# A change to a kernel

A Trainium2 kernel in raw Bass. Each change is traced through the code before it is run; then its result is given, and at the end why.

## The inputs

From the reference program:

~~~python
kernel_name = 'mk_conv_seq_d1_conv_nchw128_1a1f66'
_drawn_inputs = setup_inputs
def setup_inputs(seed: int = 0):
    np.random.seed(seed)
    _w = jnp.asarray
    def _rec_inputs():
        import jax
        import jax.numpy as jnp
        _gk = jax.random.key(seed)
        x = -0.0003957 + 1 * jax.random.normal(jax.random.fold_in(_gk, 1), (32, 128, 56, 56), jnp.float32)
        return x
    x = _rec_inputs()
    def _L0_conv_setup():
        import jax, jax.numpy as jnp
        import numpy as np
        POOL_K = 8
        THRESH = 0.05
        EPS = 1e-05
        def _round_ste(x):
            return x + jax.lax.stop_gradient(jnp.round(x) - x)
        def _quant_act_uint(x, scale, bits):
            n = 2.0 ** bits - 1.0
            return jnp.clip(_round_ste(x / scale), 0.0, n) * scale
        def _quant_weight_per_oc(w, bits):
            n = 2.0 ** (bits - 1) - 1.0
            s = jnp.max(jnp.abs(w), axis=(1, 2, 3), keepdims=True) / n
            return jnp.clip(_round_ste(w / s), -n, n) * s
        def _conv(x, w):
            return jax.lax.conv_general_dilated(x, w, window_strides=(1, 1), padding=((1, 1), (1, 1)), dimension_numbers=('NCHW', 'OIHW', 'NCHW'))
        def _predictor_mask(x):
            B, C, H, W = x.shape
            pooled = x.reshape(B, C, H // POOL_K, POOL_K, W // POOL_K, POOL_K).mean(axis=(3, 5))
            m = pooled >= THRESH
            m = jnp.repeat(jnp.repeat(m, POOL_K, axis=2), POOL_K, axis=3)
            return jax.lax.stop_gradient(m)
        key = jax.random.key(seed)
        k1, k2, k3 = jax.random.split(key, 3)
        x = jax.random.normal(k1, (32, 128, 56, 56), jnp.float32)
        w_high = jax.random.normal(k2, (128, 128, 3, 3), jnp.float32) * 0.05
        w_low = jax.random.normal(k3, (128, 128, 3, 3), jnp.float32) * 0.05
        return {'x': x, 'w_high': w_high, 'w_low': w_low, 'act_scale_high': jnp.float32(0.02), 'act_scale_low': jnp.float32(0.04)}
    _L0_conv_all = _L0_conv_setup()
    _L0_conv_in = {k: v for k, v in _L0_conv_all.items() if k in ('w_high', 'w_low', 'act_scale_high', 'act_scale_low', )}
    del _L0_conv_all
    return {
        "x": x,
        "L0_conv_w_high": _L0_conv_in["w_high"],
        "L0_conv_w_low": _L0_conv_in["w_low"],
        "L0_conv_act_scale_high": _L0_conv_in["act_scale_high"],
        "L0_conv_act_scale_low": _L0_conv_in["act_scale_low"],
    }
def setup_inputs(seed=0):
    import zlib
    import numpy as np
    out = dict(_drawn_inputs(seed))
    spreads = {}
    factors = {}
    for name, (base, spread) in spreads.items():
        noise = np.random.default_rng([zlib.crc32(name.encode()), seed]).standard_normal(out[name].shape)
        drawn = base * np.exp(spread * noise) if base else spread * noise
        out[name] = jnp.asarray(drawn.astype(out[name].dtype))
    for name, factor in factors.items():
        out[name] = (out[name] * factor).astype(out[name].dtype)
    return out
~~~

## The kernel

This version passes the check below. Parts that the changes do not touch are left out, as marked.

~~~python
from contextlib import ExitStack
import concourse.bass as bass
from concourse import mybir
ALU = mybir.AluOpType
ACT = mybir.ActivationFunctionType
AX = mybir.AxisListType
F32 = mybir.dt.float32
F16 = mybir.dt.float16
I16 = mybir.dt.int16
POOL = 8
THRESH = 0.05
# ... lines 12 to 18 stand in the diff
    assert C == P and OC == P and H == 56 and W == 56 and B % 2 == 0 and B >= 6
    BY, BX = H // POOL, W // POOL
    HW = H * W
# ... lines 22 to 39 stand in the diff
    xd = x.rearrange("b c h w -> b c (h w)")
    yd = y.rearrange("b c h w -> b c (h w)")
    with ExitStack() as ctx:
        def sb(name, shape, dt):
            return ctx.enter_context(nc.sbuf_tensor(name, shape, dt))
        def sem(name):
            return ctx.enter_context(nc.semaphore(name))
        psum = ctx.enter_context(nc.psum_tensor("psum", [P, 8, 512], F32))
        BANK = [{"A": 4 * s, "B": 4 * s + 1, "T": 4 * s + 2,
# ... lines 49 to 67 stand in the diff
        wraw = {k: sb(f"wraw_{k}", [P, TAPS, C], F32) for k in "hl"}
        wint = {k: sb(f"wint_{k}", [P, TAPS, C], I16) for k in "hl"}
        wq = {k: sb(f"wq_{k}", [P, MATS, C], F16) for k in "hl"}
        wT = {k: sb(f"wT_{k}", [P, MATS, OC], F16) for k in "hl"}
# ... lines 72 to 78 stand in the diff
        neg_q_eps = {k: sb(f"neg_q_eps_{k}", [P, 1], F32) for k in "hl"}
        w_max = {k: sb(f"w_max_{k}", [P, 1], F32) for k in "hl"}
        w_scale = {k: sb(f"w_scale_{k}", [P, 1], F32) for k in "hl"}
        w_inv = {k: sb(f"w_inv_{k}", [P, 1], F32) for k in "hl"}
        ones = sb("ones", [P, 1], F16)
        one = sb("one", [P, 1], F32)
        out_scale = {k: sb(f"out_scale_{k}", [P, 1], F32) for k in "hl"}
        inv_high = sb("inv_high", [P, 1], F32)
        ratio = sb("ratio", [P, 1], F32)
        eps_sum = {k: sb(f"eps_sum_{k}", [P, 1], F32) for k in "hl"}
        bias_part = {k: sb(f"bias_part_{k}", [P, 1], F32) for k in "hl"}
        bias = sb("bias", [P, 1], F32)
        s_scales = sem("scales_loaded")
        s_w = {k: sem(f"w_loaded_{k}") for k in "hl"}
        s_ident = sem("ident_ready")
        s_chain = {e: sem(f"setup_chain_{e}") for e in ("vector", "gpsimd")}
        s_w_inv = {k: sem(f"w_inv_ready_{k}") for k in "hl"}
        s_act = sem("act_scales_ready")
        s_border = [sem(f"borders_ready{p}") for p in range(2)]
        s_w_sum = {k: sem(f"w_sum_ready_{k}") for k in "hl"}
        s_eps_sum = {k: sem(f"eps_sum_ready_{k}") for k in "hl"}
        s_out_scales = sem("out_scales_ready")
        s_ratio = sem("ratio_ready")
        s_bias = sem("bias_ready")
        s_wq = {k: sem(f"wq_ready_{k}") for k in "hl"}
        s_wt = {k: sem(f"w_transposed_{k}") for k in "hl"}
        s_wT = {k: sem(f"wT_ready_{k}") for k in "hl"}
        s_x_start = sem("x_start_loaded")
        s_x = [sem(f"x_loaded{p}") for p in range(2)]
        s_pooled = sem("x_pooled")
        s_chosen = sem("blocks_chosen")
        s_mask = {k: sem(f"mask_ready_{k}") for k in "hl"}
        s_round = {k: sem(f"rounded_ready_{k}") for k in "hl"}
        s_clip = {k: sem(f"clipped_ready_{k}") for k in "hl"}
        s_plane = {k: sem(f"plane_ready_{k}") for k in "hl"}
        s_diff = {k: sem(f"differences_ready_{k}") for k in "hl"}
        s_upper = sem("upper_ready")
        s_lower = sem("lower_ready")
        s_neg = sem("neg_out_scale_ready")
# ... lines 118 to 124 stand in the diff
        s_stored = [sem(f"y_stored{p}") for p in range(2)]
        block = ctx.enter_context(nc.Block())
        def rows(buf, at, stride, count):
            flat = buf[:, :]
            return bass.AP(flat.tensor, flat.offset + at, [list(flat.ap[0]), [stride, count], [1, W]])
# ... lines 130 to 142 stand in the diff
            return band in FAST and not first_image(n)
# ... lines 144 to 156 stand in the diff
        def setup_link(eng, name):
            count = [0]
            def link(ins):
                count[0] += 1
                ins.then_inc(s_chain[name], 1)
                eng.wait_ge(s_chain[name], count[0])
            return link
# ... lines 164 to 169 stand in the diff
            sp.dma_start(xbuf[0][:, cut:HW], xd[0, :, cut:HW]).then_inc(s_x[0], 16)
            sp.dma_start(xbuf[1][:, :], xd[1, :, :]).then_inc(s_x[1], 16)
            def value(n, v):
# ... lines 173 to 204 stand in the diff
        def _(pool):
            nc.gpsimd.memset(zero[:, :], 0.0).then_inc(s_ident, 1)
            nc.gpsimd.memset(ones[:, :], 1.0).then_inc(s_ident, 1)
# ... lines 208 to 213 left out
            def borders(p):
                for k in "lh":
# ... lines 216 to 218 left out
                    for part in (top, sides, bottom):
# ... lines 220 to 222 left out
                        nc.gpsimd.tensor_scalar(part, src, neg_q_eps[k][:, 0:1], 1.0, ALU.add, ALU.mult
                                                ).then_inc(s_border[p], 1)
                    closing = rowsum[k][p][:, PAIRS * PITCH:PAIRS * PITCH + 2]
                    nc.gpsimd.tensor_scalar(closing, zero[:, :].to_broadcast(list(closing.shape)),
                                            neg_q_eps[k][:, 0:1], 2.0, ALU.add, ALU.mult).then_inc(s_border[p], 1)
            link = setup_link(pool, "gpsimd")
# ... lines 229 to 235 stand in the diff
            for k in "lh":
                pool.wait_ge(s_eps_sum[k], 1)
                link(nc.gpsimd.tensor_tensor(bias_part[k][:, :], eps_sum[k][:, :], out_scale[k][:, :], ALU.mult))
            nc.gpsimd.tensor_tensor(bias[:, :], bias_part["h"][:, :], bias_part["l"][:, :], ALU.add
                                    ).then_inc(s_bias, 1)
        @block.tensor
        def _(pe):
            pe.wait_ge(s_ident, 5)
            def turn_weights(k, m):
                t0, t1 = TURNS[m]
                bank = psum[:, TURN_BANKS[k][m], :].bitcast(F16)
                for t in range(t0, t1):
                    last = nc.tensor.transpose(bank[:, (t - t0) * OC:(t - t0 + 1) * OC], wq[k][:, t, :], ident[:, :])
                last.then_inc(s_wt[k], 1)
            def sum_weights(k):
                pe.wait_ge(s_wT[k], 2)
                for t in range(TAPS):
# ... lines 253 to 307 stand in the diff
            def body(i, p, _):
                n = 2 * i + p
                if early(n):
                    pe.wait_ge(s_border[p], BORDERS)
                for pair in range(BANDS // 2):
                    if first_image(n) and pair == 0:
                        pe.wait_ge(s_wT["l"], 2)
                        low(n, p, 0)
                        pe.wait_ge(s_wq["h"], 3)
                        turn_weights("h", 0)
# ... lines 318 to 329 stand in the diff
                        if k == "l":
                            pe.wait_ge(s_eps_sum["l"], 1)
                        else:
                            pe.wait_ge(s_wT["l"], 3)
# ... lines 334 to 364 stand in the diff
                bank = psum[:, TURN_BANKS[k][m], :].bitcast(F16)
                nc.scalar.copy(wT[k][:, t0:t1, :], bank[:, 0:(t1 - t0) * OC].rearrange("p (t o) -> p t o", o=OC)
                               ).then_inc(s_wT[k], 1)
            act.wait_ge(s_ident, 4)
            nc.scalar.activation(warm[:, :], zero[:, :], ACT.Relu)
# ... lines 370 to 430 stand in the diff
            link = setup_link(dve, "vector")
            def act_scales():
# ... lines 433 to 439 stand in the diff
                    if k == "l":
                        link(last)
                    else:
                        last.then_inc(s_act, 1)
            def weights(k):
# ... lines 445 to 449 left out
                nc.vector.reciprocal(w_inv[k][:, :], w_scale[k][:, :]).then_inc(s_w_inv[k], 1)
# ... lines 451 to 456 left out
                for at, of in ((G21, 6), (G01, 0)):
                    nc.vector.tensor_tensor(wq[k][:, at:at + 3, :], wq[k][:, of:of + 3, :], wq[k][:, 3:6, :],
                                            ALU.subtract).then_inc(s_wq[k], 1)
            def fast_weights(k):
                dve.wait_ge(s_wq[k], 1)
                nc.vector.tensor_tensor(outer_taps[k][:, :, :], wq[k][:, 0:3, :], wq[k][:, 6:9, :], ALU.add
                                        ).then_inc(s_taps[k], 1)
                nc.vector.tensor_scalar(half_taps[k][:, :, :], wq[k][:, 3:6, :], 0.5, None, ALU.mult
                                        ).then_inc(s_taps[k], 1)
                dve.wait_ge(s_taps[k], 2)
                for at, op in ((GP, ALU.add), (GM, ALU.subtract)):
                    nc.vector.scalar_tensor_tensor(wq[k][:, at:at + 3, :], outer_taps[k][:, :, :], 0.5,
                                                   half_taps[k][:, :, :], ALU.mult, op).then_inc(s_wq[k], 1)
            def low_ratio():
                dve.wait_ge(s_out_scales, 2)
                link(nc.vector.reciprocal(inv_high[:, :], out_scale["h"][:, :]))
                nc.vector.tensor_tensor(ratio[:, :], out_scale["l"][:, :], inv_high[:, :], ALU.mult
# ... lines 474 to 630 stand in the diff
    import concourse.bacc as bacc
    from concourse.bass_utils import run_bass_kernel_spmd
# ... lines 633 to 644 stand in the diff
    y = nc.dram_tensor("y", (b, arrays["w_high"].shape[0], h, w), F32, kind="ExternalOutput").ap()
    conv_program(nc, *args, y)
    result = run_bass_kernel_spmd(nc, [arrays], core_ids=[0])
    return result.results[0]["y"]
~~~

## The check

Each version is built for the chip and then run in the instruction-level simulator with its race detector on. The run must end, and the outputs must be finite and agree with the reference within bounds. A version can fail by a data race, a semaphore race, a deadlock, NaN or inf, wrong values, a read of memory that it has not written, or a refusal by the build. The simulator fills memory that was never written with NaN and refuses most reads of bytes that still belong to an earlier tile.

## Change 1, to the kernel above

~~~diff
--- before.py
+++ after.py
@@ -12,7 +12,7 @@
 EPS = 1e-5
 TAPS = 9
 BITS = {"h": (8, 8), "l": (4, 4)}
-def conv_program(nc, x, w_high, w_low, scale_high, scale_low, y):
+def conv_program(nc, x, w_high, w_low, scales, y):
     B, C, H, W = x.shape
     OC = w_high.shape[0]
     P = 128
@@ -22,18 +22,17 @@
     PITCH = W + 2
     PLANE = (H + 2) * PITCH + 4
     PAIRS = H // 2
-    BANDS = 4
-    T_ROWS = PAIRS // BANDS
-    N = T_ROWS * W
-    assert N <= 512
+    BAND = ((0, 8), (8, 8), (16, 4), (20, 8))
+    BANDS = len(BAND)
+    N_MAX = 8 * W
+    assert N_MAX <= 512 and sum(count for _, count in BAND) == PAIRS
     SUMS = PAIRS * PITCH + 2
-    CUT = (0, 4, BY)
+    CUT = (0, 3, BY)
     PART = [(CUT[q], CUT[q + 1]) for q in range(2)]
     FAST = (3,)
     MATS = TAPS + 12
     G21, G01, GP, GM = TAPS, TAPS + 3, TAPS + 6, TAPS + 9
     FIRST_MATS = TAPS + 6
-    OUTER = 2 * T_ROWS * PITCH + 2
     INNER_PITCH = PITCH + 2
     BORDERS = 8
     TILES = 3
@@ -49,19 +48,19 @@
                  "M0": 4 * s, "M3": 4 * s + 1, "M1": 4 * s + 2, "M2": 4 * s + 3} for s in range(2)]
         xbuf = [sb(f"xbuf{p}", [P, HW], F32) for p in range(2)]
         ybuf = [sb(f"ybuf{p}", [P, HW], F32) for p in range(2)]
-        rounded = {k: sb(f"rounded_{k}", [P, HW], I16) for k in "hl"}
+        rounded = {k: [sb(f"rounded_{k}{p}", [P, HW], I16) for p in range(2)] for k in "hl"}
         clipped = {k: sb(f"clipped_{k}", [P, HW], F16) for k in "hl"}
         plane = {k: [sb(f"plane_{k}{p}", [P, PLANE], F16) for p in range(2)] for k in "hl"}
         rowsum = {k: [sb(f"rowsum_{k}{p}", [P, SUMS], F16) for p in range(2)] for k in "hl"}
-        outer = {k: {b: [sb(f"outer_{k}{b}{p}", [P, OUTER], F16) for p in range(2)] for b in FAST} for k in "hl"}
-        inner = {k: {b: [sb(f"inner_{k}{b}{p}", [P, T_ROWS * INNER_PITCH], F16) for p in range(2)] for b in FAST}
+        outer = {k: {b: [sb(f"outer_{k}{b}{p}", [P, 2 * BAND[b][1] * PITCH + 2], F16) for p in range(2)] for b in FAST} for k in "hl"}
+        inner = {k: {b: [sb(f"inner_{k}{b}{p}", [P, BAND[b][1] * INNER_PITCH], F16) for p in range(2)] for b in FAST}
                  for k in "hl"}
         pooled = sb("pooled", [P, BY * BX], F32)
         chosen = sb("chosen", [P, BY * BX], F16)
-        mask = {k: sb(f"mask_{k}", [P, BY, W], F16) for k in "hl"}
-        shared = [sb(f"shared{s}", [P, N], F32) for s in range(2)]
-        upper = sb("upper", [P, N], F32)
-        lower = sb("lower", [P, N], F32)
+        mask = {k: [sb(f"mask_{k}{p}", [P, BY, W], F16) for p in range(2)] for k in "hl"}
+        shared = [sb(f"shared{s}", [P, N_MAX], F32) for s in range(2)]
+        upper = sb("upper", [P, N_MAX], F32)
+        lower = sb("lower", [P, N_MAX], F32)
         outer_taps = {k: sb(f"outer_taps_{k}", [P, 3, C], F16) for k in "hl"}
         half_taps = {k: sb(f"half_taps_{k}", [P, 3, C], F16) for k in "hl"}
         neg_out_scale = sb("neg_out_scale", [P, 1], F32)
@@ -72,7 +71,8 @@
         ident = sb("ident", [P, P], F16)
         zero = sb("zero", [P, 1], F16)
         warm = sb("warm", [P, 1], F16)
-        act_scale = {k: sb(f"act_scale_{k}", [P, 1], F32) for k in "hl"}
+        act_scales_sb = sb("act_scales", [P, 2], F32)
+        act_scale = {k: act_scales_sb[:, j:j + 1] for j, k in enumerate("lh")}
         inv_act = {k: sb(f"inv_act_{k}", [P, 1], F32) for k in "hl"}
         eps_int = {k: sb(f"eps_int_{k}", [P, 1], I16) for k in "hl"}
         q_eps = {k: sb(f"q_eps_{k}", [P, 1], F32) for k in "hl"}
@@ -118,7 +118,9 @@
         s_taps = {k: sem(f"tap_sums_ready_{k}") for k in "hl"}
         s_rowsum = {k: sem(f"rowsum_ready_{k}") for k in "hl"}
         s_low = sem("low_product")
+        s_low_inner = sem("low_inner_products")
         s_scaled = sem("low_scaled")
+        s_scaled_inner = sem("low_inner_scaled")
         s_high = sem("high_product")
         s_shared = sem("shared_ready")
         s_out = sem("y_rows_ready")
@@ -130,13 +132,20 @@
         PRODUCTS = {"T": ((None, 3),), "A": ((0, 0), (2, G21)), "B": ((1, G01), (3, 6)),
                     "M1": ((None, GP),), "M2": (("d1-d2", GM),), "M0": (("d0-d2", 0),), "M3": (("d1-d3", 6),)}
         def moving(k, p, band, row, dx):
+            t0, count = BAND[band]
             if row == "d1-d2":
-                return rows(inner[k][band][p], 1 + dx, INNER_PITCH, T_ROWS)
+                return rows(inner[k][band][p], 1 + dx, INNER_PITCH, count)
             if row in ("d0-d2", "d1-d3"):
-                return rows(outer[k][band][p], (row == "d1-d3") * PITCH + 1 + dx, 2 * PITCH, T_ROWS)
+                return rows(outer[k][band][p], (row == "d1-d3") * PITCH + 1 + dx, 2 * PITCH, count)
             if row is None:
-                return rows(rowsum[k][p], band * T_ROWS * PITCH + 1 + dx, PITCH, T_ROWS)
-            return rows(plane[k][p], (2 * band * T_ROWS + row) * PITCH + 1 + dx, 2 * PITCH, T_ROWS)
+                return rows(rowsum[k][p], t0 * PITCH + 1 + dx, PITCH, count)
+            return rows(plane[k][p], (2 * t0 + row) * PITCH + 1 + dx, 2 * PITCH, count)
+        def columns(band):
+            return BAND[band][1] * W
+        def fast_index(n, band):
+            return len(FAST) * (n - 1) + FAST.index(band)
+        def prepared(n, q=1):
+            return n + 1 + q
         def first_image(n):
             return isinstance(n, int) and n == 0
         def fast(n, band):
@@ -144,13 +153,13 @@
         def early(n):
             return isinstance(n, int) and n < 2
         def over_images(eng, body):
-            body(0, 0, True)
-            body(0, 1, True)
+            body(0, 0, 2)
+            body(0, 1, 2)
             with eng.Fori(1, B // 2 - 1) as i:
-                body(i, 0, True)
-                body(i, 1, True)
-            body(B // 2 - 1, 0, True)
-            body(B // 2 - 1, 1, False)
+                body(i, 0, 2)
+                body(i, 1, 2)
+            body(B // 2 - 1, 0, 1)
+            body(B // 2 - 1, 1, 0)
         TURN_BANKS = {"l": (3, 7, 3), "h": (4, 5, 3)}
         TURNS = ((0, 8), (8, FIRST_MATS), (FIRST_MATS, MATS))
         w_sum = {"l": psum[:, 3, 0:1], "h": psum[:, 7, 0:1]}
@@ -164,6 +173,7 @@
         @block.sync
         def _(sp):
             cut = PART[0][1] * POOL * W
+            sp.dma_start(act_scales_sb[:, :], scales).then_inc(s_scales, 16)
             sp.dma_start(wraw["l"][:, :, :], w_low).then_inc(s_w["l"], 16)
             sp.dma_start(xbuf[0][:, 0:cut], xd[0, :, 0:cut]).then_inc(s_x_start, 16)
             sp.dma_start(wraw["h"][:, :, :], w_high).then_inc(s_w["h"], 16)
@@ -173,32 +183,34 @@
                 return v if isinstance(n, int) else sp.snap(v)
             def load_after(i, p):
                 n = 2 * i + p
-                sp.wait_ge(s_pooled, value(n, 2 * n + 2))
+                sp.wait_ge(s_pooled, value(n, prepared(n)))
                 sp.wait_ge(s_round["l"], value(n, 2 * n + 2))
                 sp.wait_ge(s_round["h"], value(n, 2 * n + 2))
                 sp.dma_start(xbuf[p][:, :], xd[bass.ds(2 * i + p + 2, 1), :, :].rearrange("b c n -> (b c) n")
                              ).then_inc(s_x[p], 16)
-            half = HW // 2
+            half = 2 * BAND[2][0] * W
+            PARTS = ((0, half), (half, HW))
             def store(i, p, part):
                 n = 2 * i + p
+                a, b = PARTS[part]
                 sp.wait_ge(s_out, 8 * n + 4 * part + 4)
-                sp.dma_start(yd[bass.ds(n, 1), :, part * half:(part + 1) * half].rearrange("b c n -> (b c) n"),
-                             ybuf[p][:, part * half:(part + 1) * half]).then_inc(s_stored[p], 16)
+                sp.dma_start(yd[bass.ds(n, 1), :, a:b].rearrange("b c n -> (b c) n"), ybuf[p][:, a:b]
+                             ).then_inc(s_stored[p], 16)
             load_after(0, 0)
+            load_after(0, 1)
             def step(i, p, load=True):
                 store(i, p, 0)
                 if load:
-                    load_after(i + p, 1 - p)
+                    load_after(i + 1, p)
                 store(i, p, 1)
             step(0, 0)
             step(0, 1)
             with sp.Fori(1, B // 2 - 2) as i:
                 step(i, 0)
                 step(i, 1)
-            step(B // 2 - 2, 0)
-            step(B // 2 - 2, 1, load=False)
-            step(B // 2 - 1, 0, load=False)
-            step(B // 2 - 1, 1, load=False)
+            for i in range(B // 2 - 2, B // 2):
+                step(i, 0, load=False)
+                step(i, 1, load=False)
             sp.wait_ge(s_stored[0], 32 * (B // 2))
             sp.wait_ge(s_stored[1], 32 * (B // 2))
         @block.gpsimd
@@ -229,7 +241,7 @@
             borders(0)
             for k in "lh":
                 pool.wait_ge(s_w_inv[k], 1)
-                nc.gpsimd.tensor_tensor(out_scale[k][:, :], w_scale[k][:, :], act_scale[k][:, :], ALU.mult
+                nc.gpsimd.tensor_tensor(out_scale[k][:, :], w_scale[k][:, :], act_scale[k], ALU.mult
                                         ).then_inc(s_out_scales, 1)
             borders(1)
             pool.wait_ge(s_out_scales, 2)
@@ -253,55 +265,59 @@
                     last = nc.tensor.matmul(w_sum[k], wT[k][:, t, :], ones[:, :], start=(t == 0), stop=(t == TAPS - 1))
                 last.then_inc(s_w_sum[k], 1)
             def products(k, p, band, tile):
-                out = psum[:, BANK[band % 2][tile], 0:N]
+                out = psum[:, BANK[band % 2][tile], 0:columns(band)]
                 parts = [(row, mat + dx, dx) for row, mat in PRODUCTS[tile] for dx in range(3)]
                 for j, (row, mat, dx) in enumerate(parts):
                     last = nc.tensor.matmul(out, wT[k][:, mat, :], moving(k, p, band, row, dx),
                                             start=(k == "l" and j == 0), stop=(j == len(parts) - 1),
                                             skip_group_check=True)
                 return last
+            def wait_prepared(signal, n, band):
+                if first_image(n):
+                    pe.wait_ge(signal, 1 if band == 0 else 2)
+                elif band == 0:
+                    pe.wait_ge(signal, prepared(n))
             def low(n, p, band):
                 g = BANDS * n + band
                 new = not (first_image(n) and band < 2)
+                wait_prepared(s_rowsum["l"], n, band)
+                if new:
+                    pe.wait_ge(s_shared, g - 1)
                 if fast(n, band):
                     if early(n):
                         pe.wait_ge(s_wT["l"], 3)
-                    pe.wait_ge(s_diff["l"], 2 * (len(FAST) * (n - 1) + FAST.index(band) + 1))
-                    pe.wait_ge(s_shared, g - 1)
+                    pe.wait_ge(s_diff["l"], 2 * fast_index(n, band) + 2)
                     products("l", p, band, "M1")
+                    products("l", p, band, "M2").then_inc(s_low_inner, 1)
                     pe.wait_ge(s_out, 2 * g - 3)
-                    products("l", p, band, "M2")
                     products("l", p, band, "M0")
                     pe.wait_ge(s_out, 2 * g - 2)
                     products("l", p, band, "M3").then_inc(s_low, 1)
-                    return
-                if band % 2 == 0:
-                    pe.wait_ge(s_rowsum["l"], 2 * n + band // 2 + 1)
-                if new:
-                    pe.wait_ge(s_shared, g - 1)
-                products("l", p, band, "T")
-                if new:
-                    pe.wait_ge(s_out, 2 * g - 3)
-                products("l", p, band, "A")
-                if new:
-                    pe.wait_ge(s_out, 2 * g - 2)
-                products("l", p, band, "B").then_inc(s_low, 1)
+                else:
+                    products("l", p, band, "T")
+                    if new:
+                        pe.wait_ge(s_out, 2 * g - 3)
+                    products("l", p, band, "A")
+                    if new:
+                        pe.wait_ge(s_out, 2 * g - 2)
+                    products("l", p, band, "B").then_inc(s_low, 1)
             def high(n, p, band):
                 g = BANDS * n + band
-                if band % 2 == 0:
-                    pe.wait_ge(s_rowsum["h"], 2 * n + band // 2 + 1)
-                pe.wait_ge(s_scaled, g + 1)
+                wait_prepared(s_rowsum["h"], n, band)
                 if fast(n, band):
                     if early(n):
                         pe.wait_ge(s_wT["h"], 3)
-                    pe.wait_ge(s_diff["h"], 2 * (len(FAST) * (n - 1) + FAST.index(band) + 1))
+                    pe.wait_ge(s_diff["h"], 2 * fast_index(n, band) + 2)
+                    pe.wait_ge(s_scaled_inner, fast_index(n, band) + 1)
                     products("h", p, band, "M1").then_inc(s_high, 1)
                     products("h", p, band, "M2")
+                    pe.wait_ge(s_scaled, g + 1)
                     products("h", p, band, "M0").then_inc(s_high, 1)
                     products("h", p, band, "M3").then_inc(s_high, 1)
-                    return
-                for tile in "TAB":
-                    products("h", p, band, tile).then_inc(s_high, 1)
+                else:
+                    pe.wait_ge(s_scaled, g + 1)
+                    for tile in "TAB":
+                        products("h", p, band, tile).then_inc(s_high, 1)
             pe.wait_ge(s_wq["l"], 3)
             turn_weights("l", 0)
             turn_weights("l", 1)
@@ -318,12 +334,14 @@
                         turn_weights("h", 1)
                         sum_weights("l")
                         sum_weights("h")
+                        high(n, p, 0)
                         low(n, p, 1)
+                        high(n, p, 1)
                     else:
                         low(n, p, 2 * pair)
                         low(n, p, 2 * pair + 1)
-                    high(n, p, 2 * pair)
-                    high(n, p, 2 * pair + 1)
+                        high(n, p, 2 * pair)
+                        high(n, p, 2 * pair + 1)
                     if first_image(n):
                         k = "lh"[pair]
                         pe.wait_ge(s_wq[k], 5)
@@ -334,31 +352,36 @@
                         turn_weights(k, 2)
             over_images(pe, body)
         def elements(q):
+            if q is None:
+                return slice(0, HW)
             return slice(PART[q][0] * POOL * W, PART[q][1] * POOL * W)
         @block.scalar
         def _(act):
-            for k, scale in (("l", scale_low), ("h", scale_high)):
-                act.dma_start(act_scale[k][:, :], scale.to_broadcast([P, 1])).then_inc(s_scales, 16)
             def quantise(k, i, p, q):
                 n = 2 * i + p
                 if first_image(n):
+                    part = elements(q)
                     if q == 0:
                         act.wait_ge(s_x_start, 16)
                     else:
                         act.wait_ge(s_x[p], 16)
                 else:
+                    part = slice(q * HW // 2, (q + 1) * HW // 2)
                     if q == 0:
                         act.wait_ge(s_x[p], 16 * i + 16)
-                    act.wait_ge(s_clip[k], 2 * n - 1 + q)
-                nc.scalar.activation(rounded[k][:, elements(q)], xbuf[p][:, elements(q)], ACT.Relu,
+                        if not early(n):
+                            act.wait_ge(s_clip[k], prepared(n - 2))
+                nc.scalar.activation(rounded[k][p][:, part], xbuf[p][:, part], ACT.Relu,
                                      scale=inv_act[k][:, 0:1]).then_inc(s_round[k], 1)
-            def masks(n, a0, a1):
+            def masks(n, p, q=None):
+                a0, a1 = (0, BY) if q is None else PART[q]
+                act.wait_ge(s_chosen, prepared(n, 1 if q is None else q))
                 for k, sign, offset in (("l", -1.0, one[:, 0:1]), ("h", 1.0, 0.0)):
-                    if not first_image(n):
-                        act.wait_ge(s_plane[k], 2 * n)
-                    nc.scalar.activation(mask[k][:, a0:a1, :].rearrange("p a (b x) -> p (a b) x", x=POOL),
+                    if not early(n):
+                        act.wait_ge(s_plane[k], prepared(n - 2))
+                    nc.scalar.activation(mask[k][p][:, a0:a1, :].rearrange("p a (b x) -> p (a b) x", x=POOL),
                                          chosen[:, a0 * BX:a1 * BX].unsqueeze(2).to_broadcast([P, (a1 - a0) * BX, POOL]),
-                                         ACT.Identity, scale=sign, bias=offset).then_inc(s_mask[k], a1 - a0)
+                                         ACT.Identity, scale=sign, bias=offset).then_inc(s_mask[k], 1)
             def turned_weights(k, m):
                 t0, t1 = TURNS[m]
                 act.wait_ge(s_wt[k], m + 1)
@@ -370,61 +393,83 @@
             act.wait_ge(s_act, 1)
             quantise("l", 0, 0, 0)
             quantise("h", 0, 0, 0)
-            act.wait_ge(s_chosen, 1)
-            masks(0, *PART[0])
-            for k in "lh":
-                turned_weights(k, 0)
-                turned_weights(k, 1)
+            masks(0, 0, 0)
+            for m in range(2):
+                turned_weights("l", m)
             quantise("l", 0, 0, 1)
             quantise("h", 0, 0, 1)
-            act.wait_ge(s_chosen, 2)
-            masks(0, *PART[1])
+            for m in range(2):
+                turned_weights("h", m)
+            def scale_banks(bank, count, band):
+                banks = psum[:, bank:bank + count, 0:columns(band)]
+                return nc.scalar.activation(banks, banks, ACT.Identity, scale=ratio[:, 0:1])
             def low_scaled(n, band):
                 g = BANDS * n + band
+                first = BANK[band % 2]["A"]
                 if first_image(n) and band == 0:
                     act.wait_ge(s_ratio, 1)
-                act.wait_ge(s_low, g + 1)
-                tiles = TILES + fast(n, band)
-                banks = psum[:, 4 * (band % 2):4 * (band % 2) + tiles, 0:N]
-                nc.scalar.activation(banks, banks, ACT.Identity, scale=ratio[:, 0:1]).then_inc(s_scaled, 1)
+                if fast(n, band):
+                    act.wait_ge(s_low_inner, fast_index(n, band) + 1)
+                    scale_banks(first + 2, 2, band).then_inc(s_scaled_inner, 1)
+                    act.wait_ge(s_low, g + 1)
+                    scale_banks(first, 2, band).then_inc(s_scaled, 1)
+                else:
+                    act.wait_ge(s_low, g + 1)
+                    scale_banks(first, 3, band).then_inc(s_scaled, 1)
             def shared_tile(n, band):
                 g = BANDS * n + band
                 if first_image(n) and band == 0:
                     act.wait_ge(s_bias, 1)
                 act.wait_ge(s_high, TILES * g + 1)
-                nc.scalar.activation(shared[band % 2][:, :], psum[:, BANK[band % 2]["T"], 0:N], ACT.Identity,
-                                     bias=bias[:, 0:1], scale=out_scale["h"][:, 0:1]).then_inc(s_shared, 1)
-            def body(i, p, after):
+                nc.scalar.activation(shared[band % 2][:, 0:columns(band)], psum[:, BANK[band % 2]["T"], 0:columns(band)],
+                                     ACT.Identity, bias=bias[:, 0:1], scale=out_scale["h"][:, 0:1]
+                                     ).then_inc(s_shared, 1)
+            def body(i, p, ahead):
                 n = 2 * i + p
-                ahead = (i + p, 1 - p)
-                if after:
-                    quantise("l", *ahead, 0)
-                low_scaled(n, 0)
                 if first_image(n):
+                    low_scaled(n, 0)
                     for k in "lh":
                         act.wait_ge(s_w_sum[k], 1)
                         nc.scalar.activation(eps_sum[k][:, :], w_sum[k], ACT.Identity, scale=q_eps[k][:, 0:1]
                                              ).then_inc(s_eps_sum[k], 1)
-                if after:
-                    quantise("l", *ahead, 1)
+                    masks(0, 0, 1)
+                    shared_tile(n, 0)
+                    quantise("l", 0, 1, 0)
+                    quantise("l", 0, 1, 1)
+                    low_scaled(n, 1)
+                    quantise("h", 0, 1, 0)
+                    shared_tile(n, 1)
+                    quantise("h", 0, 1, 1)
+                    turned_weights("l", 2)
+                    masks(1, 1)
+                    for q in range(2):
+                        quantise("l", 1, 0, q)
+                    low_scaled(n, 2)
+                    low_scaled(n, 3)
+                    shared_tile(n, 2)
+                    shared_tile(n, 3)
+                    for q in range(2):
+                        quantise("h", 1, 0, q)
+                    turned_weights("h", 2)
+                    return
+                if ahead > 0:
+                    masks(n + 1, 1 - p)
+                if ahead > 1:
+                    quantise("l", i + 1, p, 0)
+                low_scaled(n, 0)
+                if ahead > 1:
+                    quantise("l", i + 1, p, 1)
                 low_scaled(n, 1)
                 shared_tile(n, 0)
-                if after:
-                    quantise("h", *ahead, 0)
+                if ahead > 1:
+                    quantise("h", i + 1, p, 0)
                 shared_tile(n, 1)
-                if first_image(n):
-                    turned_weights("l", 2)
-                if after:
-                    quantise("h", *ahead, 1)
+                if ahead > 1:
+                    quantise("h", i + 1, p, 1)
                 low_scaled(n, 2)
-                if after:
-                    act.wait_ge(s_chosen, n + 3)
-                    masks(n + 1, 0, BY)
                 low_scaled(n, 3)
                 shared_tile(n, 2)
                 shared_tile(n, 3)
-                if first_image(n):
-                    turned_weights("h", 2)
             over_images(act, body)
         @block.vector
         def _(dve):
@@ -433,7 +478,7 @@
                 dve.wait_ge(s_scales, 32)
                 for k in "lh":
                     top = 2.0 ** BITS[k][0] - 1.0
-                    link(nc.vector.reciprocal(inv_act[k][:, :], act_scale[k][:, :]))
+                    link(nc.vector.reciprocal(inv_act[k][:, :], act_scale[k]))
                     link(nc.vector.tensor_scalar(eps_int[k][:, :], inv_act[k][:, :], EPS, 0.0, ALU.mult, ALU.max))
                     link(nc.vector.tensor_scalar(q_eps[k][:, :], eps_int[k][:, :], top, None, ALU.min))
                     last = nc.vector.tensor_scalar(neg_q_eps[k][:, :], q_eps[k][:, :], -1.0, None, ALU.mult)
@@ -474,157 +519,169 @@
                                         ).then_inc(s_ratio, 1)
                 nc.vector.tensor_scalar(neg_out_scale[:, :], out_scale["h"][:, :], -1.0, None, ALU.mult
                                         ).then_inc(s_neg, 1)
-            def pool_part(i, p, q):
+            def pool_blocks(i, p, q=None):
                 n = 2 * i + p
-                a0, a1 = PART[q]
+                a0, a1 = (0, BY) if q is None else PART[q]
                 if first_image(n) and q == 0:
                     dve.wait_ge(s_x_start, 16)
-                elif first_image(n) or q == 0:
+                else:
                     dve.wait_ge(s_x[p], 16 * i + 16)
                 nc.vector.tensor_reduce(
                     pooled[:, a0 * BX:a1 * BX].rearrange("p (a b) -> p a b", b=BX),
                     xbuf[p][:, elements(q)].rearrange("p (a y b x) -> p a b y x", y=POOL, b=BX, x=POOL),
                     AX.XY, ALU.add).then_inc(s_pooled, 1)
-            def choose(n, a0, a1, pooled_parts):
-                dve.wait_ge(s_pooled, pooled_parts)
+            def choose(n, q=None):
+                a0, a1 = (0, BY) if q is None else PART[q]
+                dve.wait_ge(s_pooled, prepared(n, 1 if q is None else q))
                 if not first_image(n):
                     for k in "hl":
-                        dve.wait_ge(s_mask[k], BY * n)
+                        dve.wait_ge(s_mask[k], prepared(n - 1))
                 nc.vector.tensor_scalar(chosen[:, a0 * BX:a1 * BX], pooled[:, a0 * BX:a1 * BX], 1.0 / POOL ** 2, THRESH,
                                         ALU.mult, ALU.is_ge).then_inc(s_chosen, 1)
-            def clip(k, n, q):
-                dve.wait_ge(s_round[k], 2 * n + q + 1)
-                nc.vector.tensor_scalar(clipped[k][:, elements(q)], rounded[k][:, elements(q)],
+            def clip(k, n, p, q=None):
+                dve.wait_ge(s_round[k], 2 * n + 2 if q is None else q + 1)
+                nc.vector.tensor_scalar(clipped[k][:, elements(q)], rounded[k][p][:, elements(q)],
                                         2.0 ** BITS[k][0] - 1.0, q_eps[k][:, 0:1], ALU.min, ALU.subtract
                                         ).then_inc(s_clip[k], 1)
-            def apply_mask(k, n, p, q):
-                a0, a1 = PART[q]
-                dve.wait_ge(s_clip[k], 2 * n + q + 1)
-                dve.wait_ge(s_mask[k], BY * n + (a1 if first_image(n) else BY))
+            def apply_mask(k, n, p, q=None):
+                a0, a1 = (0, BY) if q is None else PART[q]
+                dve.wait_ge(s_clip[k], prepared(n, 1 if q is None else q))
+                dve.wait_ge(s_mask[k], prepared(n, 1 if q is None else q))
                 if not early(n):
                     dve.wait_ge(s_high, TILES * BANDS * (n - 1))
                 nc.vector.tensor_tensor(
                     rows(plane[k][p], (a0 * POOL + 1) * PITCH + 2, PITCH, (a1 - a0) * POOL
                          ).rearrange("p (a y) w -> p a y w", y=POOL),
                     clipped[k][:, elements(q)].rearrange("p (a y w) -> p a y w", y=POOL, w=W),
-                    mask[k][:, a0:a1, :].unsqueeze(2).to_broadcast([P, a1 - a0, POOL, W]),
+                    mask[k][p][:, a0:a1, :].unsqueeze(2).to_broadcast([P, a1 - a0, POOL, W]),
                     ALU.mult).then_inc(s_plane[k], 1)
-            def row_sums(k, n, p, q):
-                t0, t1 = PART[q][0] * POOL // 2, PART[q][1] * POOL // 2
+            def row_sums(k, n, p, q=None):
+                a0, a1 = (0, BY) if q is None else PART[q]
+                t0, t1 = a0 * POOL // 2, a1 * POOL // 2
                 if early(n):
                     dve.wait_ge(s_border[p], BORDERS)
-                dve.wait_ge(s_plane[k], 2 * n + q + 1)
+                dve.wait_ge(s_plane[k], prepared(n, 1 if q is None else q))
                 flat = plane[k][p][:, :]
                 def source(r):
                     return bass.AP(flat.tensor, flat.offset + (2 * t0 + r) * PITCH,
                                    [list(flat.ap[0]), [2 * PITCH, t1 - t0], [1, PITCH]])
                 nc.vector.tensor_tensor(rowsum[k][p][:, t0 * PITCH:t1 * PITCH].rearrange("p (t w) -> p t w", w=PITCH),
                                         source(1), source(2), ALU.add).then_inc(s_rowsum[k], 1)
-            def differences(k, n, p):
+            def differences(k, n, p, band):
                 if early(n):
                     dve.wait_ge(s_border[p], BORDERS)
-                dve.wait_ge(s_plane[k], 2 * n + 2)
+                dve.wait_ge(s_plane[k], prepared(n))
                 flat = plane[k][p][:, :]
-                for band in FAST:
-                    r0 = 2 * band * T_ROWS
-                    at = r0 * PITCH
-                    nc.vector.tensor_tensor(outer[k][band][p][:, :], flat[:, at:at + OUTER],
-                                            flat[:, at + 2 * PITCH:at + 2 * PITCH + OUTER], ALU.subtract
-                                            ).then_inc(s_diff[k], 1)
-                    d1, d2 = (bass.AP(flat.tensor, flat.offset + (r0 + r) * PITCH,
-                                      [list(flat.ap[0]), [2 * PITCH, T_ROWS], [1, INNER_PITCH]]) for r in (1, 2))
-                    nc.vector.tensor_tensor(inner[k][band][p][:, :].rearrange("p (t w) -> p t w", w=INNER_PITCH),
-                                            d1, d2, ALU.subtract).then_inc(s_diff[k], 1)
+                t0, count = BAND[band]
+                at, size = 2 * t0 * PITCH, 2 * count * PITCH + 2
+                nc.vector.tensor_tensor(outer[k][band][p][:, :], flat[:, at:at + size],
+                                        flat[:, at + 2 * PITCH:at + 2 * PITCH + size], ALU.subtract
+                                        ).then_inc(s_diff[k], 1)
+                d1, d2 = (bass.AP(flat.tensor, flat.offset + (2 * t0 + r) * PITCH,
+                                  [list(flat.ap[0]), [2 * PITCH, count], [1, INNER_PITCH]]) for r in (1, 2))
+                nc.vector.tensor_tensor(inner[k][band][p][:, :].rearrange("p (t w) -> p t w", w=INNER_PITCH),
+                                        d1, d2, ALU.subtract).then_inc(s_diff[k], 1)
+            def y_rows(p, band, e):
+                t0, count = BAND[band]
+                return rows(ybuf[p], (2 * t0 + e) * W, 2 * W, count)
+            def tile(band, name):
+                return psum[:, BANK[band % 2][name], 0:columns(band)]
+            def by_rows(flat):
+                return flat.rearrange("p (t w) -> p t w", w=W)
             def fast_rows(n, p, band):
                 g = BANDS * n + band
-                f = len(FAST) * (n - 1) + FAST.index(band)
+                f = fast_index(n, band)
                 dve.wait_ge(s_shared, g + 1)
                 dve.wait_ge(s_high, TILES * g + 2)
-                m2 = psum[:, BANK[band % 2]["M2"], 0:N]
                 for to, scale, ready in ((upper, neg_out_scale, s_upper), (lower, out_scale["h"], s_lower)):
-                    nc.vector.scalar_tensor_tensor(to[:, :], m2, scale[:, 0:1], shared[band % 2][:, :],
-                                                   ALU.mult, ALU.add).then_inc(ready, 1)
-                for e, tile, scale, part, ready in ((0, "M0", out_scale["h"], upper, s_upper),
+                    nc.vector.scalar_tensor_tensor(to[:, 0:columns(band)], tile(band, "M2"), scale[:, 0:1],
+                                                   shared[band % 2][:, 0:columns(band)], ALU.mult, ALU.add
+                                                   ).then_inc(ready, 1)
+                for e, name, scale, part, ready in ((0, "M0", out_scale["h"], upper, s_upper),
                                                     (1, "M3", neg_out_scale, lower, s_lower)):
                     dve.wait_ge(s_high, TILES * g + 2 + e)
                     dve.wait_ge(ready, f + 1)
-                    nc.vector.scalar_tensor_tensor(
-                        rows(ybuf[p], (2 * T_ROWS * band + e) * W, 2 * W, T_ROWS),
-                        psum[:, BANK[band % 2][tile], 0:N].rearrange("p (t w) -> p t w", w=W), scale[:, 0:1],
-                        part[:, :].rearrange("p (t w) -> p t w", w=W), ALU.mult, ALU.add).then_inc(s_out, 1)
+                    nc.vector.scalar_tensor_tensor(y_rows(p, band, e), by_rows(tile(band, name)), scale[:, 0:1],
+                                                   by_rows(part[:, 0:columns(band)]), ALU.mult, ALU.add
+                                                   ).then_inc(s_out, 1)
             def out_row(n, p, band, e):
                 g = BANDS * n + band
                 if e == 0:
                     dve.wait_ge(s_shared, g + 1)
                 dve.wait_ge(s_high, TILES * g + 2 + e)
-                tile = psum[:, BANK[band % 2]["AB"[e]], 0:N].rearrange("p (t w) -> p t w", w=W)
-                nc.vector.scalar_tensor_tensor(
-                    rows(ybuf[p], (2 * T_ROWS * band + e) * W, 2 * W, T_ROWS), tile, out_scale["h"][:, 0:1],
-                    shared[band % 2][:, :].rearrange("p (t w) -> p t w", w=W), ALU.mult, ALU.add).then_inc(s_out, 1)
+                nc.vector.scalar_tensor_tensor(y_rows(p, band, e), by_rows(tile(band, "AB"[e])), out_scale["h"][:, 0:1],
+                                               by_rows(shared[band % 2][:, 0:columns(band)]), ALU.mult, ALU.add
+                                               ).then_inc(s_out, 1)
+            def out_rows(n, p, band):
+                if fast(n, band):
+                    fast_rows(n, p, band)
+                else:
+                    out_row(n, p, band, 0)
+                    out_row(n, p, band, 1)
             act_scales()
             weights("l")
-            pool_part(0, 0, 0)
-            choose(0, *PART[0], 1)
-            clip("l", 0, 0)
+            pool_blocks(0, 0, 0)
+            choose(0, 0)
+            clip("l", 0, 0, 0)
             apply_mask("l", 0, 0, 0)
             row_sums("l", 0, 0, 0)
             weights("h")
-            clip("h", 0, 0)
+            clip("h", 0, 0, 0)
             apply_mask("h", 0, 0, 0)
             row_sums("h", 0, 0, 0)
             low_ratio()
-            pool_part(0, 0, 1)
-            choose(0, *PART[1], 2)
+            pool_blocks(0, 0, 1)
+            choose(0, 1)
             for k in "lh":
-                clip(k, 0, 1)
+                clip(k, 0, 0, 1)
             for k in "lh":
                 apply_mask(k, 0, 0, 1)
-            for k in "lh":
                 row_sums(k, 0, 0, 1)
-            def body(i, p, after):
+            def body(i, p, ahead):
                 n = 2 * i + p
-                m, mi, mp = n + 1, i + p, 1 - p
-                if after:
-                    pool_part(mi, mp, 0)
-                    pool_part(mi, mp, 1)
-                    choose(m, 0, BY, 2 * m + 2)
-                    clip("l", m, 0)
-                    clip("l", m, 1)
+                m, mp = n + 1, 1 - p
+                if first_image(n):
+                    pool_blocks(0, 1)
+                    out_rows(n, p, 0)
+                    choose(1)
+                    clip("l", m, mp)
+                    clip("h", m, mp)
+                    out_rows(n, p, 1)
+                    for k in "lh":
+                        fast_weights(k)
+                    pool_blocks(1, 0)
+                    choose(2)
+                    apply_mask("l", m, mp)
+                    row_sums("l", m, mp)
+                    out_rows(n, p, 2)
+                    apply_mask("h", m, mp)
+                    row_sums("h", m, mp)
+                    out_rows(n, p, 3)
+                    for k in "lh":
+                        differences(k, m, mp, 3)
+                    return
+                if ahead > 0:
+                    clip("l", m, mp)
+                    clip("h", m, mp)
+                    apply_mask("l", m, mp)
+                    apply_mask("h", m, mp)
+                    row_sums("l", m, mp)
                 if not early(n):
                     dve.wait_ge(s_stored[p], 32 * i)
-                out_row(n, p, 0, 0)
-                out_row(n, p, 0, 1)
-                if after:
-                    clip("h", m, 0)
-                if first_image(n):
-                    for k in "lh":
-                        fast_weights(k)
+                out_rows(n, p, 0)
+                if ahead > 0:
+                    row_sums("h", m, mp)
                 out_row(n, p, 1, 0)
+                if ahead > 0:
+                    differences("l", m, mp, 3)
                 out_row(n, p, 1, 1)
-                if after:
-                    apply_mask("l", m, mp, 0)
-                    clip("h", m, 1)
-                    apply_mask("l", m, mp, 1)
-                    row_sums("l", m, mp, 0)
-                    apply_mask("h", m, mp, 0)
-                    row_sums("l", m, mp, 1)
-                    differences("l", m, mp)
-                out_row(n, p, 2, 0)
-                out_row(n, p, 2, 1)
-                if after:
-                    apply_mask("h", m, mp, 1)
-                if fast(n, 3):
-                    if after:
-                        row_sums("h", m, mp, 0)
-                    fast_rows(n, p, 3)
-                else:
-                    out_row(n, p, 3, 0)
-                    if after:
-                        row_sums("h", m, mp, 0)
-                    out_row(n, p, 3, 1)
-                if after:
-                    row_sums("h", m, mp, 1)
-                    differences("h", m, mp)
+                if ahead > 0:
+                    differences("h", m, mp, 3)
+                if ahead > 1:
+                    pool_blocks(i + 1, p)
+                    choose(n + 2)
+                out_rows(n, p, 2)
+                out_rows(n, p, 3)
             over_images(dve, body)
 def kernel(x, L0_conv_w_high, L0_conv_w_low, L0_conv_act_scale_high, L0_conv_act_scale_low):
     import numpy as np
@@ -633,12 +690,10 @@
     nc = bacc.Bacc("TRN2", target_bir_lowering=False, num_devices=1)
     arrays, args = {}, []
     for name, a in (("x", x), ("w_high", L0_conv_w_high), ("w_low", L0_conv_w_low),
-                    ("act_scale_high", L0_conv_act_scale_high), ("act_scale_low", L0_conv_act_scale_low)):
+                    ("scales", np.tile(np.stack([L0_conv_act_scale_low, L0_conv_act_scale_high]), (128, 1)))):
         if a.ndim == 4 and name != "x":
             a = np.transpose(a, (0, 2, 3, 1)).reshape(a.shape[0], TAPS, a.shape[1])
         a = np.ascontiguousarray(a)
-        if a.ndim < 2:
-            a = a.reshape(1, 1)
         arrays[name] = a
         args.append(nc.dram_tensor(name, a.shape, mybir.dt.from_np(a.dtype), kind="ExternalInput").ap())
     b, _, h, w = arrays["x"].shape
~~~

### Trace

1. The hunks in order.
 - Signature: `scale_high, scale_low` become `scales`.
 - Constants: four equal bands become `BAND = ((0, 8), (8, 8), (16, 4), (20, 8))`; `CUT` is now (0, 3, 7).
 - Buffers: `rounded` and `mask` are doubled by parity; `shared`, `upper`, `lower`, `outer`, `inner` grow to 8 row pairs.
 - `act_scale` becomes two column views of `act_scales_sb` [P, 2].
 - Semaphores: `s_low_inner` and `s_scaled_inner` are added.
 - Helpers: `moving`, `columns`, `fast_index`, `prepared`; `over_images` passes 2/1/0.
 - Sync: one scales DMA on `s_scales`; image loads run two ahead; stores split at row 32.
 - Gpsimd: `act_scale[k]` is an operand without indexing.
 - Tensor: `low`/`high` waits are rewritten, and the first image's order changes.
 - Scalar: the two scale DMAs are removed; quantise, masks and scaling are rescheduled.
 - Vector: `act_scales` reciprocal operand changes; pool, choose, clip, mask and sums take whole images after image 0; `body` is reordered.
 - Host: `scales` is tiled to (128, 2).

2. Do host arrays and signature agree? `np.stack` of two scalars gives (2,), and `np.tile(..., (128, 1))` gives (128, 2) float32. The args are x, w_high, w_low, scales, then y, matching `conv_program(nc, x, w_high, w_low, scales, y)`. Column 0 is the low scale, and `enumerate("lh")` gives "l" column 0. The layout agrees.

3. Does SBUF still fit? The printed large buffers, in bytes per partition, are: xbuf, ybuf and rounded 75264; clipped 12544; plane 4 × 6736 = 26944; rowsum 4 × 3252 = 13008; outer 7440; inner 3840; mask 3136; shared/upper/lower 7168; tap sums 3072; wraw 9216; wint 4608; wq and wT 21504; ident 256. That comes to about 188000, some 184 KiB. The Trainium skill's SBUF page gives about 208 KiB usable after the descriptor scratch. The unlisted tensors are a few `[P, 1]` columns and the like, so space is no obstacle.

4. Bounds of the new bands. The pairs sum to 28, and 8 × 56 = 448 columns fit a 512-word bank. Fast band 3 has `at` = 2 × 20 × 58 = 2320 and `size` = 930; the shifted read ends at 2320 + 116 + 930 = 3366, within `PLANE` = 3368. For image 0, part 0 covers blocks 0 to 2, row sums 0 to 11, and band 0 reads sums 0 to 7 and plane rows up to 17, below the 24 filled image rows. These accesses stay inside.

5. Counting `prepared(n, q) = n + 1 + q`. Image 0 increments `s_pooled`, `s_chosen`, `s_mask`, `s_clip`, `s_plane`, `s_rowsum` twice each (q = 0 and 1); every later image once. After image n the count is n + 2, which equals `prepared(n)`. Image 0 gives 1 and 2. `s_round` still rises by two per image, since `quantise` runs q = 0 and 1, and `clip` waits on 2n + 2. The counts match.

6. Now the scales load, whose producers were replaced. Before, the scalar queue ran `act.dma_start(act_scale[k][:, :], ...).then_inc(s_scales, 16)` for "l" and "h": 16 + 16 = 32. After, those lines are gone and the sync queue runs once `sp.dma_start(act_scales_sb[:, :], scales).then_inc(s_scales, 16)`. Who consumes `s_scales`? The vector hunk at `act_scales` shows, as an unaltered line, `dve.wait_ge(s_scales, 32)`.

7. Can 32 be reached? The new DMA supplies 16; per the Trainium skill's DMA page the full 16 is what one transfer's completion adds with this increment, with no second round from the same transfer. It is not in a loop: it stands before `load_after` and before `sp.Fori`. Could another printed line raise `s_scales`? The other sync DMAs raise `s_w`, `s_x_start`, `s_x`, `s_stored`. The scalar block now issues no DMA at all in the printed lines. The lines left out in the gpsimd block (after the two memsets, inside `borders`) and in `weights` are unchanged; the old kernel's two DMAs already accounted for the full 32 by themselves. So the value stops at 16.

8. Who then stops? `act_scales()` is the first call in the vector program, ahead of `weights("l")`, and its first printed statement is that wait. The vector queue therefore performs none of its `reciprocal`, pooling or clip work. `s_act` never rises, so the scalar queue stays at `act.wait_ge(s_act, 1)`. `s_wq["l"]` never reaches 3, so the tensor queue stays at `pe.wait_ge(s_wq["l"], 3)`. The gpsimd queue needs `s_w_inv[k]`, raised by the vector `reciprocal` in `weights`. Sync runs its initial loads and then waits in `load_after(0, 0)` on `s_pooled` ≥ 2, which vector alone raises. All five queues are stuck.

9. Could something fail before that? The instructions that do run are the sync loads into separate buffers (`act_scales_sb`, `wraw`, both `xbuf` in disjoint slices), gpsimd memsets and identity work, and the warm-up `Relu` on `zero` behind `s_ident` ≥ 4. No printed accesses among them overlap without a wait between them, and there is no NaN arithmetic.

10. Remaining places, briefly. In `low`, fast band 3 issues M1 and M2 into banks 6 and 7 after `s_shared` ≥ g − 1. Bank 7 was not used by band 1's T, A, B in the same image; its previous fast reader was in image n − 1, whose output work comes before band 1's later rows on the vector queue, though the printed M2 no longer has `s_out` ≥ 2g − 3 in front. Does that leave M2 unordered against the earlier `fast_rows`? `s_shared` ≥ g − 1 covers band 1's shared tile, and that tile needed `high` of band 1, which needed `low` of band 1 with its own wait `s_out` ≥ 2(g − 2) − 2 = 2g − 6, so the earlier band 3's rows (count 2(g − 4) + 2 = 2g − 6) are done. That closes M2. `high` now takes `s_scaled_inner` before M1 and M2 and `s_scaled` before M0 and M3, matching the two `scale_banks` halves.

11. Weighing: the geometry, counts and space hold where traced. The `s_scales` threshold is short by 16 on every schedule and is met at the vector queue's first wait, before any computed value exists. The forecast is a deadlock, with no output stored.

Verdict before the run: it deadlocks (chance of passing: 3 in 100).

### Result

The version deadlocked.

~~~text
DeadlockException: Deadlock detected!
simulate(): machine quiescent with 59 timeline(s) still parked — deadlock:
  core 0 I-1211: parked on SemWait { wait: SyncWait { sync_type: semaphore, id: 108, ant_name: Some("act_scales_ready"), wait_mode: sem_ge_imm, wait_value: Some(1), wait_reg: None }, receive_overhead_ns: 4 }
  core 0 I-1492: parked on SemWait { wait: SyncWait { sync_type: semaphore, id: 100, ant_name: Some("scales_loaded"), wait_mode: sem_ge_imm, wait_value: Some(32), wait_reg: None }, receive_overhead_ns: 7 }
  core 0 I-192: parked on SemWait { wait: SyncWait { sync_type: semaphore, id: 108, ant_name: Some("act_scales_ready"), wait_mode: sem_ge_imm, wait_value: Some(1), wait_reg: None }, receive_overhead_ns: 35 }
[cut]
~~~

## Trying a fix

Steps 6 to 8 found this: I-1492 is parked on scales_loaded at 32, while the single scales DMA supplies 16. I-1211 and I-192, parked on act_scales_ready at 1, follow from it. The merged load is the change's purpose, so the threshold becomes 16.

~~~diff
--- before.py
+++ after.py
@@ -476,5 +476,5 @@
             link = setup_link(dve, "vector")
             def act_scales():
-                dve.wait_ge(s_scales, 32)
+                dve.wait_ge(s_scales, 16)
                 for k in "lh":
                     top = 2.0 ** BITS[k][0] - 1.0
~~~

One transfer now meets its one wait, and 16 is its full completion, so both columns have landed before the reciprocals. No buffer or count is added. The risk is a second fault in the rescheduled code that the early stop hid: the two-ahead loads, the whole-image counts, or M2 ahead of its old wait. Recounting the printed waits shows every producer reachable and each buffer reuse ordered, which makes a pass likely. Chance of passing: 88 in 100.

The patched version passed the check.

The run confirms that 16 is the right threshold and that the rescheduled code behind the wait completes without a race or a wrong value in the simulator; the patched version was not run on a chip. The patch cures the fault: the vector queue still waits for the whole load. It gives up no overlap and no part of the change, and the printed code shows no other wait on `s_scales`.

## Why change 1 failed

The deciding rule comes from the code and the Trainium skill's DMA page: one DMA with completion increment 16 raises its semaphore by 16 and no more, and the full 16 means that all its data has landed. Before the change, the scalar queue's loop issued two such loads, so the wait for 32 was exact. A chip would hang too, because nothing there supplies the other 16.

The trace in hindsight. The forecast of a deadlock was right. Steps 6 and 7 decided it and hold.

Step 7 rested partly on left-out gpsimd and `weights` lines, arguing that the old two loads already made 32; the pass with 16 fits that. Step 8 named `s_w_inv[k]` for gpsimd. The second wait parked on `act_scales_ready` suggests that it stops earlier, likely at a left-out wait ahead of the border writes, which read `neg_q_eps`. Its dependence on the vector queue stands either way.

The patched version differs from the failing one only in the threshold, so its pass raises no objection in the simulator to the space, bands, counts and banks of the change.

To carry over. When several DMAs that increment one semaphore are merged into one, recount the total that the remaining DMA supplies and compare it with every wait on that semaphore, including waits on another engine that appear only as unaltered context.
